# A change to a kernel

A Trainium2 kernel in raw Bass. Each change is traced through the code before it is run; then its result is given, and at the end why.

## The inputs

From the reference program:

~~~python
kernel_name = 'mk_gps_d1_gnn_r8_ff7e29'
~~~

The reference program's inputs, by name, type and shape:

~~~text
x: float32 [12500, 256]
src: int32 [200000]
dst: int32 [200000]
edge_weight: float32 [200000]
L0_gnn_weight: float32 [256, 256]
L0_mix_wq: float32 [256, 256]
L0_mix_wk: float32 [256, 256]
L0_mix_wv: float32 [256, 256]
L0_mix_wo: float32 [256, 256]
L0_mix_bo: float32 [256]
L0_mix_ln_k_g: float32 [64]
L0_mix_ln_k_b: float32 [64]
L0_mix_ln_v_g: float32 [64]
L0_mix_ln_v_b: float32 [64]
L0_ffn_ln_w: float32 [256]
L0_ffn_ln_b: float32 [256]
L0_ffn_W: float32 [256, 256]
L0_ffn_b: float32 [256]
~~~

## The kernel

This version passes the check below. Parts that the changes do not touch are left out, as marked.

~~~python
from contextlib import ExitStack
import concourse.bass as bass
from concourse import mybir
F32 = mybir.dt.float32
F32R = mybir.dt.float32r
I32 = mybir.dt.int32
U32 = mybir.dt.uint32
ALU = mybir.AluOpType
ACT = mybir.ActivationFunctionType
AX_X = mybir.AxisListType.X
N, D, E = 12500, 256, 200000
HEADS, HD = 4, 64
STEPS = 30
EPS = 1e-5
R = 125
TILES = N // R
KC = 17
CAP = KC * 128
PAIRS = 5
ROUND = 2 * PAIRS
ROUNDS = TILES // ROUND
SLOTS = 3 * PAIRS
TRIPS = STEPS // 3
NSLOT = ROUNDS * TRIPS * SLOTS
EARLY_G = 20
EARLY_X = 10
A_RING = 5
A_LOOPS = TILES // 2 // A_RING
KV_STEPS = 10
F_EDGES = 48 * (EARLY_G // 2 + 1)
K_RING = 5
LAST_B = TILES // KV_STEPS - 1
G_ROUNDS = (TILES - EARLY_G) // ROUND
UC = 125
BLOCKS, BLOCK = 125, 1600
def spread(n, steps):
    return [list(range(n * s // steps, n * (s + 1) // steps)) for s in range(steps)]
def grouped(counts):
    assert sum(counts) == KC
    return [list(range(sum(counts[:k]), sum(counts[:k + 1]))) for k in range(len(counts))]
class Plan:
    def __init__(self, steps, first, groups, hot_lag, mul_lag, tail):
        self.gather = [[] for _ in range(steps)]
        self.hot = [[] for _ in range(steps)]
        self.mul = [[] for _ in range(steps)]
        for k, chunks in enumerate(groups):
            self.gather[first + k] += chunks
            self.hot[first + k + hot_lag] += chunks
            self.mul[first + k + mul_lag] += chunks
        self.first = first
        self.copy, self.transpose, self.multiply, self.read = tail
F_GROUPS = grouped((2, 1, 2, 1, 2, 1, 2, 1, 2, 1, 2))
F_G = Plan(SLOTS, 0, F_GROUPS, 1, 2, (12, 13, 14, 14))
B_G = [Plan(KV_STEPS, 0, spread(KC, 4), 1, 1, (4, 5, 6, 6)), Plan(KV_STEPS, 4, spread(KC, 4), 1, 1, (8, 9, 9, 9))]
SPLIT = (3, 6, 9, 12)
X_BIAS, X_TRANSPOSE, X_MULTIPLY, X_STATS, X_MEAN, X_VAR, X_NORM = 0, 1, 3, 4, 5, 6, 8
def build(nc, x, src, dst, ew, w_gnn, wq, wk_t, wv_t, wo_t, bo, gk, bk, gv, bv, ln_w, ln_b, wf_t, bf, out):
    xn_d = nc.dram_tensor("xn_d", [N, D], F32).ap()
    x1a_d = nc.dram_tensor("x1a_d", [N, D], F32).ap()
    x1_d = nc.dram_tensor("x1_d", [N, D], F32).ap()
    h0_d = nc.dram_tensor("h0_d", [N, D], F32).ap()
    gen_d = nc.dram_tensor("gen_d", [N + R, D], F32).ap()
    def rows(t, tile, n=1):
        return t[bass.ds(tile * R, n * R), :].rearrange("(t p) f -> p t f", p=R)
    ctx = ExitStack()
    with ctx:
        def sb(name, shape, dt=F32):
            return ctx.enter_context(nc.sbuf_tensor(name, shape, dt))
        made = {}
        def S(name):
            if name not in made:
                made[name] = ctx.enter_context(nc.semaphore(name))
            return made[name]
# ... lines 74 to 78 left out
        lane_f = sb("lane_f", [128, 3])
        below = sb("below", [128, R])
        base_i = sb("base_i", [128, TILES], I32)
        base_f = sb("base_f", [128, TILES])
        minus_half = sb("minus_half", [128, 8])
        zeros = sb("zeros", [128, 2, D])
# ... lines 85 to 105 left out
        d_cmp = sb("d_cmp", [128, BLOCK])
        d_row = (d_blk, d_nxt)
        heads = sb("heads", [128, 128])
        p_t = sb("p_t", [128, 24])
        blk_i = sb("blk_i", [128, 2], I32)
        off_row = sb("off_row", [1, TILES + 4], I32)
        ok_col = sb("ok_col", [128, 2])
        u_src = sb("u_src", [128, 1], I32)
        u_dst = sb("u_dst", [128, 1], I32)
        u_w = sb("u_w", [128, 1])
        u_row = sb("u_row", [128, R], I32)
        u_eq = sb("u_eq", [128, R])
        u_low = sb("u_low", [128, R])
        u_t = sb("u_t", [128, 4])
        u_idx = sb("u_idx", [128, 1], I32)
        u_g = sb("u_g", [128, D])
        u_gw = sb("u_gw", [128, D])
        u_r = sb("u_r", [128, D])
        a_x = [sb(f"a_x{b}", [128, 2, D]) for b in range(A_RING)]
        a_n = [sb(f"a_n{b}", [128, 2, D]) for b in range(A_RING)]
        a_st = [sb(f"a_st{b}", [128, 2, 3]) for b in range(A_RING)]
        a_ve = [sb(f"a_ve{b}", [128, 2]) for b in range(A_RING)]
        a_rs = [sb(f"a_rs{b}", [128, 2]) for b in range(A_RING)]
        k_x = [sb(f"k_x{b}", [128, D]) for b in range(K_RING)]
        k_t = [sb(f"k_t{b}", [128, 2, R]) for b in range(2)]
        k_sq = sb("k_sq", [128, 2 * D])
        k_ss = sb("k_ss", [128, 8])
        k_sd = [sb(f"k_sd{b}", [128, 8]) for b in range(2)]
        eps_col = sb("eps_col", [128, 1])
# ... lines 135 to 150 left out
        g_u = sb("g_u", [128, D])
# ... lines 152 to 165 left out
        H = [sb(f"H{q}", [128, 2, D]) for q in range(PAIRS)]
        T = [sb(f"T{q}", [128, 2, D]) for q in range(PAIRS)]
        O = [sb(f"O{q}", [128, 2, D]) for q in range(PAIRS)]
# ... lines 169 to 176 left out
        banks = [ctx.enter_context(nc.psum_tensor(f"bank{b}", [128, 512], F32)) for b in range(8)]
        TR = banks[0:3]
        MM = banks[3:6]
        AGG = banks[6]
        XB = banks[7]
        K_TR, K_MM = banks[0:2], banks[3:5]
        K_ACC = [banks[2], banks[5]]
        dst_blocks = dst.rearrange("(b k) -> b k", k=BLOCK)
        block = ctx.enter_context(nc.Block())
        def carry(eng):
            eng.sem_inc(S("passed"), 1)
        def trips_of_f(eng, body):
            with eng.Fori(0, G_ROUNDS) as r:
                with eng.Fori(r * TRIPS, r * TRIPS + (TRIPS - 1)) as t:
                    body(t, r, False, True, True, False)
                body(r * TRIPS + (TRIPS - 1), r, True, True, True, False)
            for r in range(G_ROUNDS, ROUNDS):
                with eng.Fori(r * TRIPS, r * TRIPS + (TRIPS - 1)) as t:
                    body(t, r, False, False, r < ROUNDS - 1, False)
                body(r * TRIPS + TRIPS - 1, r, True, False, r < ROUNDS - 1, r == ROUNDS - 1)
        def splits(t, s):
            return t * len(SPLIT) + len([k for k in SPLIT if k <= s])
        def x_use(t, g):
            return t * 2 + EARLY_G if g else t + TILES
        def g_use(t):
            return t * 2 + (EARLY_G + 1)
        @block.sync
        def _(sp):
            sp.dma_start(d_blk[0:BLOCKS, :], dst_blocks).then_inc(S("dst_loaded"), 16)
            sp.wait_ge(S("dst_next_filled"), 1)
            sp.dma_start(d_nxt[0:BLOCKS - 1, :], dst[1:1 + (BLOCKS - 1) * BLOCK].rearrange("(b k) -> b k", k=BLOCK)).then_inc(S("dst_loaded"), 16)
            sp.dma_start(d_nxt[BLOCKS - 1:BLOCKS, 0:BLOCK - 1], dst[(BLOCKS - 1) * BLOCK + 1:E].unsqueeze(0)).then_inc(S("dst_loaded"), 16)
            for t, a in ((w_kv[:, :, 0:D], wk_t), (w_kv[:, :, D:2 * D], wv_t), (w_agg[:], w_gnn), (w_wq[:], wq),
                         (w_wo[:], wo_t), (w_raw[:], wf_t)):
                sp.dma_start(t, a.rearrange("(b p) n -> p b n", p=128)).then_inc(S("weights_loaded"), 16)
            sp.dma_start(c_row[:], bf.partition_broadcast(128)).then_inc(S("weights_loaded"), 16)
            sp.dma_start(bo_row[:], bo.partition_broadcast(128)).then_inc(S("weights_loaded"), 16)
            for b in range(2):
                sp.dma_start(lnw_c[:, b:b + 1], ln_w[b * 128:(b + 1) * 128].unsqueeze(1)).then_inc(S("weights_loaded"), 16)
                sp.dma_start(lnb_c[:, b:b + 1], ln_b[b * 128:(b + 1) * 128].unsqueeze(1)).then_inc(S("weights_loaded"), 16)
                sp.dma_start(gk_row[:, b * HD:(b + 1) * HD], gk.partition_broadcast(128)).then_inc(S("weights_loaded"), 16)
                sp.dma_start(bk_row[:, b * HD:(b + 1) * HD], bk.partition_broadcast(128)).then_inc(S("weights_loaded"), 16)
                sp.dma_start(gv_col[b * HD:(b + 1) * HD, :], gv.unsqueeze(1)).then_inc(S("weights_loaded"), 16)
                sp.dma_start(bv_col[b * HD:(b + 1) * HD, :], bv.unsqueeze(1)).then_inc(S("weights_loaded"), 16)
            def a_load(p, b):
                sp.dma_start(a_x[b][0:R], rows(x, p * 2, 2)).then_inc(S(f"a_loaded{b}"), 16)
            for b in range(A_RING):
                a_load(b, b)
            with sp.Fori(0, A_LOOPS - 1) as i:
                for b in range(A_RING):
                    sp.wait_ge(S("a_normed"), i * A_RING + (b + 1))
                    a_load(i * A_RING + (b + A_RING), b)
            sp.wait_ge(S("offsets_ready"), 1)
            n_u = sp.value_load(off_row[0:1, TILES:TILES + 1], min_val=1, max_val=E // UC)
            with sp.Fori(0, n_u) as i:
                sp.wait_ge(S("u_added"), i * 16)
                sp.dma_start(u_src[0:UC], src[bass.ds(i * UC, UC)].unsqueeze(1)).then_inc(S("u_loaded"), 16)
                sp.dma_start(u_dst[0:UC], dst[bass.ds(i * UC, UC)].unsqueeze(1)).then_inc(S("u_loaded"), 16)
                sp.dma_start(u_w[0:UC], ew[bass.ds(i * UC, UC)].unsqueeze(1)).then_inc(S("u_loaded"), 16)
                sp.dma_start(u_row[0:UC], dst[bass.ds(i * UC, UC)].partition_broadcast(UC)).then_inc(S("u_loaded"), 16)
            def g_load(j, e, before):
                if before is not None:
                    for c in range(KC):
                        sp.wait_ge(S(f"gathered{c}"), before * 16)
                    carry(sp)
                    sp.wait_ge(S("edge_scalars_ready"), before * 2)
                off = sp.value_load(off_row[0:1, bass.ds(j, 1)], min_val=0, max_val=E - CAP)
                for t, a in ((src_cur, src), (dst_cur, dst), (w_cur, ew)):
                    sp.dma_start(t[e][:], a[bass.ds(off, CAP)].rearrange("(p k) -> p k", k=KC)).then_inc(S(f"edges_loaded{e}"), 16)
            def g_rows(j):
                sp.wait_ge(S("messages_copied"), j)
                sp.dma_start(g_u[0:R], gen_d[bass.ds(j * R, R), :]).then_inc(S("g_rows_loaded"), 16)
                sp.wait_ge(S("g_done"), j)
                sp.dma_start(g_x[0:R], x[bass.ds(j * R, R), :]).then_inc(S("g_rows_loaded"), 16)
            def g_store(j):
                sp.wait_ge(S("g_done"), j + 1)
                sp.dma_start(x1a_d[bass.ds(j * R, R), :], g_out[0:R]).then_inc(S("g_stored"), 16)
            def x_load(i):
                sp.wait_ge(S("x_summed"), i)
                sp.wait_ge(S("g_stored"), i * 16 + (EARLY_X + 1) * 16)
                sp.dma_start(x_n[0:R], xn_d[bass.ds(i * R + EARLY_X * R, R), :]).then_inc(S("x_rows_loaded"), 16)
                sp.dma_start(x_a[0:R], x1a_d[bass.ds(i * R + EARLY_X * R, R), :]).then_inc(S("x_rows_loaded"), 16)
            def x_store(i):
                sp.wait_ge(S("x_summed"), i + 1)
                sp.dma_start(x1_d[bass.ds(i * R + EARLY_X * R, R), :], x_1[0:R]).then_inc(S("x_sum_stored"), 16)
                sp.wait_ge(S("x_normed"), i + 1)
                sp.dma_start(h0_d[bass.ds(i * R + EARLY_X * R, R), :], x_h[0:R]).then_inc(S("x_h_stored"), 16)
            def load_h(r, pairs):
                sp.wait_ge(S("h_next_used"), r * PAIRS)
                for q in pairs:
                    carry(sp)
                    sp.wait_ge(S("x_h_stored"), r * (ROUND * 16) + (q + 1) * 32)
                    sp.dma_start(h_next[q][0:R], rows(h0_d, r * ROUND + (ROUND + 2 * q), 2)).then_inc(S(f"h_next_loaded{q}"), 16)
            def load_x(r):
                sp.wait_ge(S("early_x_stored"), 16 * PAIRS)
                sp.wait_ge(S("out_ready"), r * PAIRS)
                carry(sp)
                sp.wait_ge(S("x_sum_stored"), r * (ROUND * 16))
                for q in range(PAIRS):
                    sp.dma_start(x_cur[q][0:R], rows(x1_d, r * ROUND + 2 * q, 2)).then_inc(S(f"x_cur_loaded{q}"), 16)
            for b in range(A_RING):
                sp.wait_ge(S(f"a_stored{b}"), 16 * A_LOOPS)
            sp.wait_ge(S("u_added"), n_u * 16)
            def k_load(t, b):
                sp.dma_start(k_x[b][0:R], xn_d[bass.ds(t * R, R), :]).then_inc(S(f"k_loaded{b}"), 16)
            for b in range(K_RING):
                k_load(b, b)
# ... lines 284 to 305 left out
            for q in range(PAIRS):
                sp.wait_ge(S("g_stored"), 16 * (2 * q + 2))
                sp.dma_start(T[q][0:R], rows(xn_d, 2 * q, 2)).then_inc(S(f"early_rows_loaded{q}"), 16)
                sp.dma_start(O[q][0:R], rows(x1a_d, 2 * q, 2)).then_inc(S(f"early_rows_loaded{q}"), 16)
            x_load(0)
            for q in range(PAIRS):
                sp.wait_ge(S("early_summed"), q + 1)
                sp.dma_start(rows(x1_d, 2 * q, 2), x_cur[q][0:R]).then_inc(S("early_x_stored"), 16)
            def f_trip(t, r, end, g, xx, last):
                if g:
# ... lines 316 to 329 left out
                if end:
                    for q in range(PAIRS):
                        sp.wait_ge(S("out_ready"), r * PAIRS + (q + 1))
                        sp.dma_start(rows(out, r * ROUND + 2 * q, 2), O[q][0:R]).then_inc(S(f"out_stored{q}"), 16)
            trips_of_f(sp, f_trip)
            for q in range(PAIRS):
                sp.wait_ge(S(f"out_stored{q}"), 16 * ROUNDS)
            sp.wait_ge(S("edges_loaded0"), F_EDGES + 48 * (TILES - EARLY_G))
            sp.wait_ge(S("zeroed"), 16 * (TILES // 2 + 1))
        @block.gpsimd
        def _(pool):
            pool.memset(d_nxt[:], 1 << 20).then_inc(S("dst_next_filled"), 1)
            pool.memset(ident[:], 0.0).then_inc(S("pool_own"), 1)
            pool.memset(below[:], 0.0).then_inc(S("pool_own"), 1)
            pool.iota(iota_i[:], pattern=[[1, R]], base=0, channel_multiplier=0).then_inc(S("iotas_made"), 1)
# ... lines 345 to 353 left out
            for k in range(2):
                pool.indirect_dma_start(d_row[k][0:TILES, :], None, dst_blocks,
                                        bass.IndirectOffsetOnAxis(ap=blk_i[0:TILES, k:k + 1], axis=0)).then_inc(S("blocks_gathered"), 16)
            def rstd(out_, var, n, after, value, done):
                pool.wait_ge(S(after), value)
                pool.tensor_tensor(out_, var, minus_half[0:R, 0:n], ALU.pow).then_inc(S(done), 1)
            with pool.Fori(0, A_LOOPS) as i:
                for b in range(A_RING):
                    rstd(a_rs[b][0:R], a_ve[b][0:R], 2, "a_variance", i * A_RING + (b + 1), "a_rstd")
            for b in range(A_RING):
                pool.wait_ge(S(f"a_stored{b}"), 16 * A_LOOPS)
            pool.wait_ge(S("zeroed"), 16 * (TILES // 2 + 1))
            pool.wait_ge(S("offsets_ready"), 1)
            n_u = pool.value_load(off_row[0:1, TILES:TILES + 1], min_val=1, max_val=E // UC)
            with pool.Fori(0, n_u) as i:
                pool.wait_ge(S("u_loaded"), i * 64 + 64)
                carry(pool)
                pool.indirect_dma_start(u_g[0:UC, :], None, xn_d,
                                        bass.IndirectOffsetOnAxis(ap=u_src[0:UC, 0:1], axis=0)).then_inc(S("u_gathered"), 16)
                pool.wait_ge(S("u_rows_ready"), i + 1)
                carry(pool)
# ... lines 375 to 377 left out
            def gather(j, c, e, loads):
                if c == 0:
                    pool.wait_ge(S(f"edges_loaded{e}"), loads)
                pool.wait_ge(S("chunks_multiplied"), j * KC + (c + 1))
                carry(pool)
                pool.indirect_dma_start(gat[c][:], None, xn_d, bass.IndirectOffsetOnAxis(ap=src_cur[e][:, c:c + 1], axis=0)).then_inc(S(f"gathered{c}"), 16)
            def b_trip(i, last):
                for s in range(KV_STEPS):
                    for g in range(2):
                        for c in B_G[g].gather[s]:
                            gather(i * 2 + g, c, g, i * 48 + 48)
# ... lines 389 to 393 left out
            def x_bias(i):
                pool.wait_ge(S("x_rows_loaded"), i * 32 + 32)
                pool.tensor_tensor(x_a[0:R], x_a[0:R], bo_row[0:R], ALU.add).then_inc(S("x_biased"), 1)
            def x_sum(i):
                pool.wait_ge(S("x_sum_stored"), i * 16)
                pool.wait_ge(S("x_normed"), i)
                pool.wait_ge(S("x_biased"), i + 1)
                pool.wait_ge(S("attention_copied"), i + 1)
                pool.tensor_tensor(x_1[0:R], x_r[0:R], x_a[0:R], ALU.add).then_inc(S("x_summed"), 1)
            def g_add_uncovered(j, t):
                pool.wait_ge(S("g_rows_loaded"), j * 32 + 32)
                pool.wait_ge(S("sums_copied"), t + 1)
                pool.tensor_tensor(g_agg[0:R], g_c[0:R], g_u[0:R], ALU.add).then_inc(S("messages_copied"), 1)
            def g_add_x(j, t):
                pool.wait_ge(S("g_stored"), j * 16)
                pool.wait_ge(S("relu_done"), t + 1)
                pool.tensor_tensor(g_out[0:R], g_r[0:R], g_x[0:R], ALU.add).then_inc(S("g_done"), 1)
            def x_rstd(i):
                rstd(x_rs[0:R], x_ve[0:R], 1, "x_variance", i + 1, "x_rstd")
            def f_rstd(n, q):
                rstd(rs[q][0:R], ve[q][0:R], 2, "variance", n + 1, "rstd")
# ... lines 415 to 430 left out
                        g_add_uncovered(t + EARLY_G, t)
                    if g and s == F_G.read:
                        g_add_x(t + EARLY_G, t)
            trips_of_f(pool, f_trip)
        @block.scalar
        def _(act):
            act.wait_ge(S("zeros_made"), 1)
            with act.Fori(0, TILES // 2) as i:
                act.dma_start(rows(gen_d, i * 2, 2), zeros[0:R]).then_inc(S("zeroed"), 16)
            act.dma_start(gen_d[N:N + R, :], zeros[0:R, 0, :]).then_inc(S("zeroed"), 16)
            with act.Fori(0, A_LOOPS) as i:
                for b in range(A_RING):
                    act.wait_ge(S("a_normed"), i * A_RING + (b + 1))
                    act.dma_start(rows(xn_d, i * (2 * A_RING) + 2 * b, 2), a_n[b][0:R]).then_inc(S(f"a_stored{b}"), 16)
            def xb_copy(v):
                act.wait_ge(S("xb_transposed"), v + 1)
                nc.scalar.activation(xb_t[:].rearrange("p b r -> p (b r)"), XB[:, 0:2 * R], ACT.Copy).then_inc(S("xb_copied"), 1)
            def x_copy(t, use):
                act.wait_ge(S("x_summed"), t)
                act.wait_ge(S("xb_multiplied"), use + 1)
                nc.scalar.activation(x_r[0:R], XB[0:R, 0:D], ACT.Copy).then_inc(S("attention_copied"), 1)
            def g_sums(j):
                act.wait_ge(S("chunks_multiplied"), j * KC + 2 * KC)
                nc.scalar.activation(g_c[0:R], AGG[0:R, 0:D], ACT.Copy).then_inc(S("sums_copied"), 1)
            def g_relu(t):
                act.wait_ge(S("xb_multiplied"), g_use(t) + 1)
                nc.scalar.activation(g_r[0:R], XB[0:R, 0:D], ACT.Relu).then_inc(S("relu_done"), 1)
            def k_copy(t, b):
                act.wait_ge(S("k_transposed"), t + 1)
                nc.scalar.activation(k_t[b][:].rearrange("p b r -> p (b r)"), K_TR[b][:, 0:2 * R], ACT.Copy).then_inc(S("k_copied"), 1)
            def k_square(t, b):
                act.wait_ge(S("k_projected"), t + 1)
                act.wait_ge(S("k_squares_summed"), t)
                nc.scalar.activation(k_sq[0:R], K_MM[b][0:R, :], ACT.Square).then_inc(S("k_squared"), 1)
                act.wait_ge(S("k_squares_summed"), t + 1)
                nc.scalar.activation(k_sd[b][0:R], k_ss[0:R], ACT.Sqrt, bias=eps_col[0:R, 0:1], scale=1.0 / HD).then_inc(S("k_deviation"), 1)
            k_copy(0, 0)
# ... lines 468 to 471 left out
            def b_trip(i, last):
                for s in range(KV_STEPS):
                    t = i * KV_STEPS + s
                    if not (last and s + 3 >= KV_STEPS):
                        k_copy(t + 3, (s + 3) % 2)
                    if not (last and s + 2 >= KV_STEPS):
                        k_square(t + 2, s % 2)
                    for g in range(2):
                        if B_G[g].transpose == s:
                            xb_copy(i * 2 + g)
# ... lines 482 to 484 left out
            for q in range(PAIRS):
                b = q % 3
                act.wait_ge(S("early_transposed"), q + 1)
                if q >= 3:
                    act.wait_ge(S("early_multiplied"), q - 2)
                nc.scalar.activation(v_t[b][:].rearrange("p t b r -> p (t b r)"), TR[b][:, 0:4 * R], ACT.Copy).then_inc(S("early_copied"), 1)
            def tanh(n, q):
                act.wait_ge(S("h_ready"), n + 1)
                nc.scalar.activation(T[q][0:R], H[q][0:R], ACT.Tanh).then_inc(S("tanh_done"), 1)
            def silu(n, q):
                act.wait_ge(S("u_done"), n + 1)
                nc.scalar.activation(T[q][0:R], T[q][0:R], ACT.Silu).then_inc(S("silu_done"), 1)
            def copy_t(n, b, split, multiplied):
                if multiplied is not None:
                    act.wait_ge(S("multiplied"), multiplied)
                act.wait_ge(S("transposed"), n + 1)
                nc.scalar.activation((v_high if split else v_t)[b][:].rearrange("p t b r -> p (t b r)"), TR[b][:, 0:4 * R], ACT.Copy).then_inc(S("transposed_copied"), 1)
            tanh(0, 0)
# ... lines 503 to 531 left out
        def _(dve):
            count = [0]
            def link(ins):
                count[0] += 1
                ins.then_inc(S("vector_own"), 1)
                dve.wait_ge(S("vector_own"), count[0])
            v = nc.vector
            v.memset(zeros[:], 0.0).then_inc(S("zeros_made"), 1)
            v.memset(ones[:], 1.0).then_inc(S("ones_made"), 1)
            v.memset(minus_half[:], -0.5).then_inc(S("vector_const"), 1)
            v.memset(eps_col[:], EPS).then_inc(S("vector_const"), 1)
            v.memset(k_sum[:], 0.0).then_inc(S("vector_const"), 1)
            v.memset(kv_t[:], 0.0).then_inc(S("vector_const"), 1)
            v.memset(p_t[:], 0.0).then_inc(S("vector_const"), 1)
            dve.wait_ge(S("iotas_made"), 4)
            v.tensor_copy(iota_f[:], iota_i[:]).then_inc(S("vector_const"), 1)
            v.tensor_copy(base_f[:], base_i[:]).then_inc(S("vector_const"), 1)
            v.tensor_copy(lane_f[:], lane_i[:]).then_inc(S("vector_const"), 1)
            dve.wait_ge(S("vector_const"), 8)
            dve.wait_ge(S("dst_loaded"), 48)
            dve.wait_ge(S("masks_made"), 2)
            link(v.tensor_copy(p_t[0:BLOCKS, 12:13], d_blk[0:BLOCKS, 0:1]))
            v.tensor_scalar(heads[0:BLOCKS, 0:BLOCKS], ident[0:BLOCKS, 0:BLOCKS], p_t[0:BLOCKS, 12:13], None, ALU.mult).then_inc(S("heads_ready"), 1)
            link(v.tensor_tensor(d_cmp[0:BLOCKS, :], d_nxt[0:BLOCKS, :], d_blk[0:BLOCKS, :], ALU.is_lt))
            link(v.tensor_reduce(p_t[0:BLOCKS, 9:10], d_cmp[0:BLOCKS, :], AX_X, ALU.add))
            dve.wait_ge(S("heads_spread"), 1)
            for k in range(2):
                link(v.tensor_scalar(d_cmp[0:TILES, 0:BLOCKS], XB[0:TILES, 0:BLOCKS], lane_f[0:TILES, 1 + k:2 + k], None, ALU.is_lt))
                link(v.tensor_reduce(p_t[0:TILES, k:k + 1], d_cmp[0:TILES, 0:BLOCKS], AX_X, ALU.add))
            link(v.tensor_scalar(p_t[0:TILES, 2:4], p_t[0:TILES, 0:2], -1.0, 0.0, ALU.add, ALU.max))
            v.tensor_copy(blk_i[0:TILES, :], p_t[0:TILES, 2:4]).then_inc(S("blocks_found"), 1)
            dve.wait_ge(S("blocks_gathered"), 32)
            for k in range(2):
                link(v.tensor_scalar(d_cmp[0:TILES, :], d_row[k][0:TILES, :], lane_f[0:TILES, 1 + k:2 + k], None, ALU.is_lt))
                link(v.tensor_reduce(p_t[0:TILES, 4 + k:5 + k], d_cmp[0:TILES, :], AX_X, ALU.add))
            link(v.scalar_tensor_tensor(out=p_t[0:TILES, 6:8], in0=p_t[0:TILES, 2:4], scalar=float(BLOCK), in1=p_t[0:TILES, 4:6], op0=ALU.mult, op1=ALU.add))
            link(v.tensor_tensor(p_t[0:TILES, 8:9], p_t[0:TILES, 7:8], p_t[0:TILES, 6:7], ALU.subtract))
            link(v.tensor_scalar(p_t[0:TILES, 8:9], p_t[0:TILES, 8:9], float(CAP), None, ALU.is_gt))
            link(v.tensor_tensor(p_t[0:BLOCKS, 9:10], p_t[0:BLOCKS, 9:10], p_t[0:BLOCKS, 8:9], ALU.add))
            link(v.tensor_scalar(p_t[0:TILES, 10:11], p_t[0:TILES, 6:7], float(E - CAP), None, ALU.min))
            v.tensor_scalar(heads[0:TILES, 0:TILES], ident[0:TILES, 0:TILES], p_t[0:TILES, 10:11], None, ALU.mult).then_inc(S("windows_ready"), 1)
            dve.wait_ge(S("windows_spread"), 1)
            v.tensor_copy(off_row[0:1, 0:TILES], XB[0:1, 128:128 + TILES]).then_inc(S("vector_own2"), 1)
            link(v.tensor_scalar(ok_col[:, 1:2], XB[:, 256:257], 1.0, None, ALU.min))
            link(v.tensor_scalar(ok_col[:, 0:1], ok_col[:, 1:2], -1.0, 1.0, ALU.mult, ALU.add))
            dve.wait_ge(S("vector_own2"), 1)
            v.tensor_scalar(off_row[0:1, TILES:TILES + 1], ok_col[0:1, 1:2], float(E // UC - 1), 1.0, ALU.mult, ALU.add).then_inc(S("offsets_ready"), 1)
            dve.wait_ge(S("weights_loaded"), 20 * 16)
            for b in range(2):
                heads_of = w_kv[:, b, :].rearrange("p (h d) -> p h d", d=HD)
                link(v.tensor_reduce(w_mean[:, b, :], heads_of, AX_X, ALU.add))
                link(v.tensor_scalar(w_mean[:, b, :], w_mean[:, b, :], 1.0 / HD, None, ALU.mult))
                v.tensor_tensor(heads_of, heads_of, w_mean[:, b, :].unsqueeze(2).broadcast_to([128, 8, HD]), ALU.subtract).then_inc(S("w_kv_ready"), 1)
            for b in range(2):
                link(v.tensor_scalar(w_ffn[:, b, :], w_raw[:, b, :], lnw_c[:, b:b + 1], None, ALU.mult))
# ... lines 587 to 589 left out
            for b in range(2):
                link(v.scalar_tensor_tensor(out=w_ffn[:, b, :], in0=AGG[:, 0:D], scalar=-1.0 / D, in1=w_ffn[:, b, :], op0=ALU.mult, op1=ALU.add))
            link(v.tensor_tensor(c_row[:], XB[:, 0:D], c_row[:], ALU.add))
            link(v.tensor_copy(w_high[:], w_ffn[:]))
            link(v.tensor_tensor(w_low[:], w_ffn[:], w_high[:], ALU.subtract))
            v.memset(p_t[:, 21:22], 0.0).then_inc(S("w_ffn_ready"), 1)
            def a_bn(i, b):
                dve.wait_ge(S(f"a_loaded{b}"), i * 16 + 16)
                v.bn_stats(a_st[b][0:R].rearrange("p t k -> p (t k)"), a_x[b][0:R].rearrange("p t f -> p f t")).then_inc(S("a_stats"), 1)
            def a_var(i, b):
                dve.wait_ge(S("a_stats"), i * A_RING + (b + 1))
                v.tensor_scalar(a_ve[b][0:R], a_st[b][0:R, :, 2], 1.0 / D, EPS, ALU.mult, ALU.add).then_inc(S("a_variance"), 1)
            def a_norm(i, b):
                dve.wait_ge(S("a_rstd"), i * A_RING + (b + 1))
                dve.wait_ge(S(f"a_stored{b}"), i * 16)
                for t in range(2):
                    last = v.tensor_scalar(a_n[b][0:R, t, :], a_x[b][0:R, t, :], a_st[b][0:R, t, 1:2], a_rs[b][0:R, t:t + 1], ALU.subtract, ALU.mult)
                last.then_inc(S("a_normed"), 1)
            a_bn(0, 0)
            a_var(0, 0)
            def a_loop(i, last):
                for b in range(A_RING):
                    if b < A_RING - 1:
                        a_bn(i, b + 1)
                        a_var(i, b + 1)
                    elif not last:
                        a_bn(i + 1, 0)
                        a_var(i + 1, 0)
                    a_norm(i, b)
            with dve.Fori(0, A_LOOPS - 1) as i:
                a_loop(i, False)
            a_loop(A_LOOPS - 1, True)
            dve.wait_ge(S("offsets_ready"), 1)
            n_u = dve.value_load(off_row[0:1, TILES:TILES + 1], min_val=1, max_val=E // UC)
            with dve.Fori(0, n_u) as i:
                def u_link(ins, step):
                    ins.then_inc(S("u_own"), 1)
                    dve.wait_ge(S("u_own"), i * 9 + step)
                dve.wait_ge(S("u_loaded"), i * 64 + 64)
                u_link(v.tensor_copy(u_t[0:UC, 0:1], u_dst[0:UC]), 1)
                u_link(v.tensor_scalar(u_t[0:UC, 1:2], u_w[0:UC], ok_col[0:UC, 1:2], None, ALU.mult), 2)
                u_link(v.tensor_scalar(u_eq[0:UC], u_row[0:UC], u_t[0:UC, 0:1], None, ALU.is_equal), 3)
                u_link(v.tensor_tensor(u_low[0:UC], u_eq[0:UC], below[0:UC], ALU.mult), 4)
                u_link(v.tensor_reduce(u_t[0:UC, 2:3], u_low[0:UC], AX_X, ALU.max), 5)
                u_link(v.tensor_tensor(u_t[0:UC, 3:4], lane_f[0:UC, 0:1], u_t[0:UC, 0:1], ALU.subtract), 6)
                u_link(v.tensor_tensor(u_t[0:UC, 3:4], u_t[0:UC, 3:4], u_t[0:UC, 2:3], ALU.mult), 7)
                u_link(v.tensor_tensor(u_t[0:UC, 3:4], u_t[0:UC, 3:4], u_t[0:UC, 0:1], ALU.add), 8)
                u_link(v.tensor_copy(u_idx[0:UC], u_t[0:UC, 3:4]), 9)
                dve.wait_ge(S("u_gathered"), i * 16 + 16)
                v.tensor_scalar(u_gw[0:UC], u_g[0:UC], u_t[0:UC, 1:2], None, ALU.mult).then_inc(S("u_weighted"), 1)
                dve.wait_ge(S("u_multiplied"), i + 1)
                v.tensor_copy(u_r[0:UC], XB[0:UC, 0:D]).then_inc(S("u_rows_ready"), 1)
            def g_scalars(j, e, loads):
                dve.wait_ge(S(f"edges_loaded{e}"), loads)
                dve.wait_ge(S("hot_ready"), j * KC)
                v.tensor_scalar(d_loc[:], dst_cur[e][:], base_f[:, bass.ds(j, 1)], None, ALU.subtract).then_inc(S("edge_scalars_ready"), 1)
                v.tensor_scalar(w_loc[:], w_cur[e][:], ok_col[:, 0:1], None, ALU.mult).then_inc(S("edge_scalars_ready"), 1)
            def g_hot(j, c):
                if c == 0:
                    dve.wait_ge(S("edge_scalars_ready"), j * 2 + 2)
                dve.wait_ge(S("chunks_multiplied"), j * KC + (c + 1))
                v.tensor_scalar(hot[c][:], iota_f[:], d_loc[:, c:c + 1], w_loc[:, c:c + 1], ALU.is_equal, ALU.mult).then_inc(S("hot_ready"), 1)
            def g_copy(j):
                dve.wait_ge(S("g_rows_loaded"), j * 32 + 32)
                dve.wait_ge(S("chunks_multiplied"), j * KC + 2 * KC)
                v.tensor_tensor(g_agg[0:R], AGG[0:R, 0:D], g_u[0:R], ALU.add).then_inc(S("messages_copied"), 1)
            def g_read(j, use):
                dve.wait_ge(S("g_stored"), j * 16)
                dve.wait_ge(S("xb_multiplied"), use + 1)
                v.scalar_tensor_tensor(out=g_out[0:R], in0=XB[0:R, 0:D], scalar=0.0, in1=g_x[0:R], op0=ALU.max, op1=ALU.add).then_inc(S("g_done"), 1)
            def k_stats(t):
                dve.wait_ge(S("k_squared"), t + 1)
                v.tensor_reduce(k_ss[0:R], k_sq[0:R].rearrange("p (h d) -> p h d", d=HD), AX_X, ALU.add).then_inc(S("k_squares_summed"), 1)
# ... lines 663 to 719 left out
            def x_stats(i):
                dve.wait_ge(S("x_summed"), i + 1)
                v.bn_stats(x_st[0:R], x_1[0:R]).then_inc(S("x_stats"), 1)
            def x_mean(i):
                dve.wait_ge(S("x_stats"), i + 1)
                carry(dve)
                v.bn_aggr(x_mv[0:R], x_st[0:R]).then_inc(S("x_mean"), 1)
            def x_var(i):
                dve.wait_ge(S("x_mean"), i + 1)
                v.tensor_scalar(x_ve[0:R], x_mv[0:R, 1:2], EPS, None, ALU.add).then_inc(S("x_variance"), 1)
            def x_norm(i):
                dve.wait_ge(S("x_h_stored"), i * 16)
                dve.wait_ge(S("x_rstd"), i + 1)
                v.tensor_scalar(x_h[0:R], x_1[0:R], x_mv[0:R, 0:1], x_rs[0:R, 0:1], ALU.subtract, ALU.mult).then_inc(S("x_normed"), 1)
            def early_norm(q):
                dve.wait_ge(S("early_rstd"), q + 1)
                for t in range(2):
                    last = v.tensor_scalar(H[q][0:R, t, :], x_cur[q][0:R, t, :], st[q][0:R, t, 1:2], rs[q][0:R, t:t + 1], ALU.subtract, ALU.mult)
                last.then_inc(S("h_ready"), 1)
# ... lines 739 to 741 left out
            for q in range(PAIRS):
# ... lines 743 to 745 left out
                dve.wait_ge(S("early_summed"), q + 1)
                v.bn_stats(st[q][0:R].rearrange("p t k -> p (t k)"), x_cur[q][0:R].rearrange("p t f -> p f t")).then_inc(S("early_stats"), 1)
                dve.wait_ge(S("early_stats"), q + 1)
                v.tensor_scalar(ve[q][0:R], st[q][0:R, :, 2], 1.0 / D, EPS, ALU.mult, ALU.add).then_inc(S("early_variance"), 1)
                if q >= 1:
                    early_norm(q - 1)
            early_norm(PAIRS - 1)
            def f_sum(n, q):
                dve.wait_ge(S("tanh_done"), n + 1)
                v.scalar_tensor_tensor(out=T[q][0:R], in0=T[q][0:R], scalar=0.01, in1=H[q][0:R], op0=ALU.mult, op1=ALU.add).then_inc(S("u_done"), 1)
            def f_stats(n, q):
                dve.wait_ge(S("silu_done"), n + 1)
                v.bn_stats(st[q][0:R].rearrange("p t k -> p (t k)"), T[q][0:R].rearrange("p t f -> p f t")).then_inc(S("stats"), 1)
            def f_var(n, q):
                dve.wait_ge(S("stats"), n + 1)
                v.tensor_scalar(ve[q][0:R], st[q][0:R, :, 2], 1.0 / D, EPS, ALU.mult, ALU.add).then_inc(S("variance"), 1)
            def f_low(n, b):
                dve.wait_ge(S("transposed_copied"), n + 1)
                v.tensor_tensor(v_low[b][:].rearrange("p t b r -> p (t b r)"), TR[b][:, 0:4 * R], v_high[b][:].rearrange("p t b r -> p (t b r)"), ALU.subtract).then_inc(S("low_ready"), 1)
            def f_scale(n, q, b):
                dve.wait_ge(S("rstd"), n + 1)
                dve.wait_ge(S("multiplied"), n + 1)
                for t in range(2):
                    last = v.scalar_tensor_tensor(out=H[q][0:R, t, :], in0=MM[b][0:R, t * D:(t + 1) * D], scalar=rs[q][0:R, t:t + 1],
                                                  in1=c_row[0:R], op0=ALU.mult, op1=ALU.add)
                last.then_inc(S("h_ready"), 1)
# ... lines 772 to 828 left out
        def _(pe):
# ... lines 830 to 832 left out
            pe.wait_ge(S("heads_ready"), 1)
            mm(XB[:, 0:BLOCKS], ones[0:BLOCKS, :], heads[0:BLOCKS, 0:BLOCKS], start=True, stop=True).then_inc(S("heads_spread"), 1)
            pe.wait_ge(S("windows_ready"), 1)
            mm(XB[:, 128:128 + TILES], ones[0:TILES, :], heads[0:TILES, 0:TILES], start=True, stop=True)
            mm(XB[:, 256:257], ones[0:BLOCKS, :], p_t[0:BLOCKS, 9:10], start=True, stop=True).then_inc(S("windows_spread"), 1)
            pe.wait_ge(S("w_scaled"), 1)
            pe.wait_ge(S("offsets_ready"), 1)
            for b in range(2):
                mm(AGG[:, 0:D], ones[:], w_ffn[:, b, :], start=b == 0, stop=b == 1)
# ... lines 842 to 846 left out
            with pe.Fori(0, n_u) as i:
                pe.wait_ge(S("u_weighted"), i + 1)
                mm(XB[0:UC, 0:D], u_eq[0:UC, 0:UC], u_gw[0:UC, :], start=True, stop=True).then_inc(S("u_multiplied"), 1)
            pe.wait_ge(S("u_rows_ready"), n_u)
            def g_chunk(j, c):
                pe.wait_ge(S(f"gathered{c}"), j * 16 + 16)
                pe.wait_ge(S("hot_ready"), j * KC + (c + 1))
                if c == 0:
                    pe.wait_ge(S("messages_copied"), j)
                mm(AGG[0:R, 0:D], hot[c][:], gat[c][:], start=c == 0, stop=c == KC - 1).then_inc(S("chunks_multiplied"), 1)
            def xb_transpose(rows_, gs, xs):
                if gs is not None:
                    pe.wait_ge(S("g_done"), gs)
                if xs is not None:
                    pe.wait_ge(S("x_summed"), xs)
                for b in range(2):
                    last = tp(XB[:, b * R:(b + 1) * R], rows_[0:R, b * 128:(b + 1) * 128], ident[0:R, 0:R])
                last.then_inc(S("xb_transposed"), 1)
            def xb_multiply(w, use):
                pe.wait_ge(S("xb_copied"), use + 1)
                for b in range(2):
                    last = mm(XB[0:R, 0:D], xb_t[:, b, :], w[:, b, :], start=b == 0, stop=b == 1)
                last.then_inc(S("xb_multiplied"), 1)
            def g_transpose(j, gs, xs):
                pe.wait_ge(S("messages_copied"), j + 1)
                xb_transpose(g_agg, gs, xs)
            def x_transpose(i, gs, xs):
                pe.wait_ge(S("x_rows_loaded"), i * 32 + 32)
                xb_transpose(x_n, gs, xs)
            def k_transpose(loads, s):
                b, c = s % 2, s % K_RING
                pe.wait_ge(S(f"k_loaded{c}"), loads * 16)
                for h in range(2):
                    last = tp(K_TR[b][:, h * R:(h + 1) * R], k_x[c][0:R, h * 128:(h + 1) * 128], ident[0:R, 0:R])
                last.then_inc(S("k_transposed"), 1)
            def k_project(t, b, normed):
                pe.wait_ge(S("k_copied"), t + 1)
                if normed is not None:
                    pe.wait_ge(S("k_normed"), normed)
                for h in range(2):
                    last = mm(K_MM[b][0:R, :], k_t[b][:, h, :], w_kv[:, h, :], start=h == 0, stop=h == 1)
                last.then_inc(S("k_projected"), 1)
            def k_outer(t, b, first, final):
                pe.wait_ge(S("k_normed"), t + 1)
                for hp in range(2):
                    last = mm(K_ACC[hp][:, 0:128], k_n[b][0:R, D + hp * 128:D + (hp + 1) * 128], k_n[b][0:R, hp * 128:(hp + 1) * 128],
                              start=first, stop=final)
                last.then_inc(S("k_outer_done"), 1)
# ... lines 895 to 936 left out
            def early_transpose(q):
                pe.wait_ge(S(f"early_rows_loaded{q}"), 32)
                if q >= 3:
                    pe.wait_ge(S("early_copied"), q - 2)
                for t in range(2):
                    for h in range(2):
                        last = tp(TR[q % 3][:, (t * 2 + h) * R:(t * 2 + h + 1) * R], T[q][0:R, t, h * 128:(h + 1) * 128], ident[0:R, 0:R])
                last.then_inc(S("early_transposed"), 1)
# ... lines 945 to 955 left out
            def f_transpose(n, q, b):
                pe.wait_ge(S("silu_done"), n + 1)
                for t in range(2):
                    for h in range(2):
                        last = tp(TR[b][:, (t * 2 + h) * R:(t * 2 + h + 1) * R], T[q][0:R, t, h * 128:(h + 1) * 128], ident[0:R, 0:R])
                last.then_inc(S("transposed"), 1)
# ... lines 962 to 999 left out
_INS = ["x", "src", "dst", "ew", "w_gnn", "wq", "wk_t", "wv_t", "wo_t", "bo", "gk", "bk", "gv", "bv", "ln_w", "ln_b", "wf_t", "bf"]
def kernel(**inputs):
# ... lines 1002 to 1014 left out
    for name in _INS:
        t = _np.ascontiguousarray(laid[name])
        arrays[f"in_{name}"] = t
        args.append(nc.dram_tensor(f"in_{name}", t.shape, _mybir.dt.from_np(t.dtype), kind="ExternalInput").ap())
    args.append(nc.dram_tensor("out_rows", (N, D), _mybir.dt.float32, kind="ExternalOutput").ap())
# ... lines 1020 to 1023 left out
~~~

## The check

Each version is built for the chip and then run in the instruction-level simulator with its race detector on. The run must end, and the outputs must be finite and agree with the reference within bounds. A version can fail by a data race, a semaphore race, a deadlock, NaN or inf, wrong values, a read of memory that it has not written, or a refusal by the build. The simulator fills memory that was never written with NaN and refuses most reads of bytes that still belong to an earlier tile. The race detector takes semaphore waits and drains, with what follows from them, as order. Queue order serves between TensorE's matmuls and transposes, except in the row-tile case below; on another engine it does not order a compute instruction's write after an earlier compute instruction's read, whatever the distance. It also counts as data races, when nothing orders them, two engines on one PSUM bank and 32-partition quadrant, reads included; two matmuls from different row tiles of one tiling mode into one bank and quadrant; and two Pool instructions in which different Q7 cores both read or both write the same 16 partitions, the cores being counted from each operand's start partition. A wait on an engine's compute instruction covers its earlier compute instructions. Most reads of SBUF or PSUM bytes last written under another tensor's name are refused, padding included.

## Change 1, to the kernel above

~~~diff
--- before.py
+++ after.py
@@ -109,6 +109,7 @@
         p_t = sb("p_t", [128, 24])
         blk_i = sb("blk_i", [128, 2], I32)
         off_row = sb("off_row", [1, TILES + 4], I32)
+        gen_row = sb("gen_row", [1, TILES], I32)
         ok_col = sb("ok_col", [128, 2])
         u_src = sb("u_src", [128, 1], I32)
         u_dst = sb("u_dst", [128, 1], I32)
@@ -125,6 +126,7 @@
         a_n = [sb(f"a_n{b}", [128, 2, D]) for b in range(A_RING)]
         a_st = [sb(f"a_st{b}", [128, 2, 3]) for b in range(A_RING)]
         a_ve = [sb(f"a_ve{b}", [128, 2]) for b in range(A_RING)]
+        a_sh = [sb(f"a_sh{b}", [128, 2]) for b in range(A_RING)]
         a_rs = [sb(f"a_rs{b}", [128, 2]) for b in range(A_RING)]
         k_x = [sb(f"k_x{b}", [128, D]) for b in range(K_RING)]
         k_t = [sb(f"k_t{b}", [128, 2, R]) for b in range(2)]
@@ -206,6 +208,10 @@
             sp.wait_ge(S("dst_next_filled"), 1)
             sp.dma_start(d_nxt[0:BLOCKS - 1, :], dst[1:1 + (BLOCKS - 1) * BLOCK].rearrange("(b k) -> b k", k=BLOCK)).then_inc(S("dst_loaded"), 16)
             sp.dma_start(d_nxt[BLOCKS - 1:BLOCKS, 0:BLOCK - 1], dst[(BLOCKS - 1) * BLOCK + 1:E].unsqueeze(0)).then_inc(S("dst_loaded"), 16)
+            def a_load(p, b):
+                sp.dma_start(a_x[b][0:R], rows(x, p * 2, 2)).then_inc(S(f"a_loaded{b}"), 16)
+            for b in range(A_RING):
+                a_load(b, b)
             for t, a in ((w_kv[:, :, 0:D], wk_t), (w_kv[:, :, D:2 * D], wv_t), (w_agg[:], w_gnn), (w_wq[:], wq),
                          (w_wo[:], wo_t), (w_raw[:], wf_t)):
                 sp.dma_start(t, a.rearrange("(b p) n -> p b n", p=128)).then_inc(S("weights_loaded"), 16)
@@ -218,14 +224,15 @@
                 sp.dma_start(bk_row[:, b * HD:(b + 1) * HD], bk.partition_broadcast(128)).then_inc(S("weights_loaded"), 16)
                 sp.dma_start(gv_col[b * HD:(b + 1) * HD, :], gv.unsqueeze(1)).then_inc(S("weights_loaded"), 16)
                 sp.dma_start(bv_col[b * HD:(b + 1) * HD, :], bv.unsqueeze(1)).then_inc(S("weights_loaded"), 16)
-            def a_load(p, b):
-                sp.dma_start(a_x[b][0:R], rows(x, p * 2, 2)).then_inc(S(f"a_loaded{b}"), 16)
-            for b in range(A_RING):
-                a_load(b, b)
+            def a_store(i, b):
+                sp.wait_ge(S("a_normed"), i * A_RING + (b + 1))
+                sp.dma_start(rows(xn_d, i * (2 * A_RING) + 2 * b, 2), a_n[b][0:R]).then_inc(S(f"a_stored{b}"), 16)
             with sp.Fori(0, A_LOOPS - 1) as i:
                 for b in range(A_RING):
-                    sp.wait_ge(S("a_normed"), i * A_RING + (b + 1))
+                    a_store(i, b)
                     a_load(i * A_RING + (b + A_RING), b)
+            for b in range(A_RING):
+                a_store(A_LOOPS - 1, b)
             sp.wait_ge(S("offsets_ready"), 1)
             n_u = sp.value_load(off_row[0:1, TILES:TILES + 1], min_val=1, max_val=E // UC)
             with sp.Fori(0, n_u) as i:
@@ -245,7 +252,8 @@
                     sp.dma_start(t[e][:], a[bass.ds(off, CAP)].rearrange("(p k) -> p k", k=KC)).then_inc(S(f"edges_loaded{e}"), 16)
             def g_rows(j):
                 sp.wait_ge(S("messages_copied"), j)
-                sp.dma_start(g_u[0:R], gen_d[bass.ds(j * R, R), :]).then_inc(S("g_rows_loaded"), 16)
+                row = sp.value_load(gen_row[0:1, bass.ds(j, 1)], min_val=0, max_val=N - R)
+                sp.dma_start(g_u[0:R], gen_d[bass.ds(row, R), :]).then_inc(S("g_rows_loaded"), 16)
                 sp.wait_ge(S("g_done"), j)
                 sp.dma_start(g_x[0:R], x[bass.ds(j * R, R), :]).then_inc(S("g_rows_loaded"), 16)
             def g_store(j):
@@ -335,7 +343,6 @@
             for q in range(PAIRS):
                 sp.wait_ge(S(f"out_stored{q}"), 16 * ROUNDS)
             sp.wait_ge(S("edges_loaded0"), F_EDGES + 48 * (TILES - EARLY_G))
-            sp.wait_ge(S("zeroed"), 16 * (TILES // 2 + 1))
         @block.gpsimd
         def _(pool):
             pool.memset(d_nxt[:], 1 << 20).then_inc(S("dst_next_filled"), 1)
@@ -362,9 +369,11 @@
                     rstd(a_rs[b][0:R], a_ve[b][0:R], 2, "a_variance", i * A_RING + (b + 1), "a_rstd")
             for b in range(A_RING):
                 pool.wait_ge(S(f"a_stored{b}"), 16 * A_LOOPS)
-            pool.wait_ge(S("zeroed"), 16 * (TILES // 2 + 1))
             pool.wait_ge(S("offsets_ready"), 1)
+            n_zero = pool.value_load(off_row[0:1, TILES + 1:TILES + 2], min_val=1, max_val=TILES // 2)
             n_u = pool.value_load(off_row[0:1, TILES:TILES + 1], min_val=1, max_val=E // UC)
+            pool.wait_ge(S("zeroed"), n_zero * 16 + 16)
+            carry(pool)
             with pool.Fori(0, n_u) as i:
                 pool.wait_ge(S("u_loaded"), i * 64 + 64)
                 carry(pool)
@@ -434,14 +443,21 @@
             trips_of_f(pool, f_trip)
         @block.scalar
         def _(act):
-            act.wait_ge(S("zeros_made"), 1)
-            with act.Fori(0, TILES // 2) as i:
-                act.dma_start(rows(gen_d, i * 2, 2), zeros[0:R]).then_inc(S("zeroed"), 16)
-            act.dma_start(gen_d[N:N + R, :], zeros[0:R, 0, :]).then_inc(S("zeroed"), 16)
+            def a_norm(i, b):
+                act.wait_ge(S("a_shifts"), i * A_RING + (b + 1))
+                act.wait_ge(S(f"a_stored{b}"), i * 16)
+                for t in range(2):
+                    last = nc.scalar.activation(a_n[b][0:R, t, :], a_x[b][0:R, t, :], ACT.Identity, bias=a_sh[b][0:R, t:t + 1], scale=a_rs[b][0:R, t:t + 1])
+                last.then_inc(S("a_normed"), 1)
             with act.Fori(0, A_LOOPS) as i:
                 for b in range(A_RING):
-                    act.wait_ge(S("a_normed"), i * A_RING + (b + 1))
-                    act.dma_start(rows(xn_d, i * (2 * A_RING) + 2 * b, 2), a_n[b][0:R]).then_inc(S(f"a_stored{b}"), 16)
+                    a_norm(i, b)
+            act.wait_ge(S("zeros_made"), 1)
+            act.dma_start(gen_d[N:N + R, :], zeros[0:R, 0, :]).then_inc(S("zeroed"), 16)
+            act.wait_ge(S("offsets_ready"), 1)
+            n_zero = act.value_load(off_row[0:1, TILES + 1:TILES + 2], min_val=1, max_val=TILES // 2)
+            with act.Fori(0, n_zero) as i:
+                act.dma_start(rows(gen_d, i * 2, 2), zeros[0:R]).then_inc(S("zeroed"), 16)
             def xb_copy(v):
                 act.wait_ge(S("xb_transposed"), v + 1)
                 nc.scalar.activation(xb_t[:].rearrange("p b r -> p (b r)"), XB[:, 0:2 * R], ACT.Copy).then_inc(S("xb_copied"), 1)
@@ -547,7 +563,7 @@
             v.tensor_copy(iota_f[:], iota_i[:]).then_inc(S("vector_const"), 1)
             v.tensor_copy(base_f[:], base_i[:]).then_inc(S("vector_const"), 1)
             v.tensor_copy(lane_f[:], lane_i[:]).then_inc(S("vector_const"), 1)
-            dve.wait_ge(S("vector_const"), 8)
+            dve.wait_ge(S("vector_const"), 9)
             dve.wait_ge(S("dst_loaded"), 48)
             dve.wait_ge(S("masks_made"), 2)
             link(v.tensor_copy(p_t[0:BLOCKS, 12:13], d_blk[0:BLOCKS, 0:1]))
@@ -560,6 +576,29 @@
                 link(v.tensor_reduce(p_t[0:TILES, k:k + 1], d_cmp[0:TILES, 0:BLOCKS], AX_X, ALU.add))
             link(v.tensor_scalar(p_t[0:TILES, 2:4], p_t[0:TILES, 0:2], -1.0, 0.0, ALU.add, ALU.max))
             v.tensor_copy(blk_i[0:TILES, :], p_t[0:TILES, 2:4]).then_inc(S("blocks_found"), 1)
+            def a_bn(i, b):
+                dve.wait_ge(S(f"a_loaded{b}"), i * 16 + 16)
+                v.bn_stats(a_st[b][0:R].rearrange("p t k -> p (t k)"), a_x[b][0:R].rearrange("p t f -> p f t")).then_inc(S("a_stats"), 1)
+            def a_var(i, b):
+                dve.wait_ge(S("a_stats"), i * A_RING + (b + 1))
+                v.tensor_scalar(a_ve[b][0:R], a_st[b][0:R, :, 2], 1.0 / D, EPS, ALU.mult, ALU.add).then_inc(S("a_variance"), 1)
+            def a_shift(i, b):
+                dve.wait_ge(S("a_rstd"), i * A_RING + (b + 1))
+                v.scalar_tensor_tensor(out=a_sh[b][0:R], in0=a_st[b][0:R, :, 1], scalar=-1.0, in1=a_rs[b][0:R], op0=ALU.mult, op1=ALU.mult).then_inc(S("a_shifts"), 1)
+            a_bn(0, 0)
+            a_var(0, 0)
+            def a_loop(i, last):
+                for b in range(A_RING):
+                    if b < A_RING - 1:
+                        a_bn(i, b + 1)
+                        a_var(i, b + 1)
+                    elif not last:
+                        a_bn(i + 1, 0)
+                        a_var(i + 1, 0)
+                    a_shift(i, b)
+            with dve.Fori(0, A_LOOPS - 1) as i:
+                a_loop(i, False)
+            a_loop(A_LOOPS - 1, True)
             dve.wait_ge(S("blocks_gathered"), 32)
             for k in range(2):
                 link(v.tensor_scalar(d_cmp[0:TILES, :], d_row[k][0:TILES, :], lane_f[0:TILES, 1 + k:2 + k], None, ALU.is_lt))
@@ -575,7 +614,9 @@
             link(v.tensor_scalar(ok_col[:, 1:2], XB[:, 256:257], 1.0, None, ALU.min))
             link(v.tensor_scalar(ok_col[:, 0:1], ok_col[:, 1:2], -1.0, 1.0, ALU.mult, ALU.add))
             dve.wait_ge(S("vector_own2"), 1)
-            v.tensor_scalar(off_row[0:1, TILES:TILES + 1], ok_col[0:1, 1:2], float(E // UC - 1), 1.0, ALU.mult, ALU.add).then_inc(S("offsets_ready"), 1)
+            link(v.tensor_scalar(off_row[0:1, TILES:TILES + 1], ok_col[0:1, 1:2], float(E // UC - 1), 1.0, ALU.mult, ALU.add))
+            link(v.tensor_scalar(gen_row[:], base_f[0:1, :], ok_col[0:1, 1:2], None, ALU.mult))
+            v.tensor_scalar(off_row[0:1, TILES + 1:TILES + 2], ok_col[0:1, 1:2], float(TILES // 2 - 1), 1.0, ALU.mult, ALU.add).then_inc(S("offsets_ready"), 1)
             dve.wait_ge(S("weights_loaded"), 20 * 16)
             for b in range(2):
                 heads_of = w_kv[:, b, :].rearrange("p (h d) -> p h d", d=HD)
@@ -593,48 +634,23 @@
             link(v.tensor_copy(w_high[:], w_ffn[:]))
             link(v.tensor_tensor(w_low[:], w_ffn[:], w_high[:], ALU.subtract))
             v.memset(p_t[:, 21:22], 0.0).then_inc(S("w_ffn_ready"), 1)
-            def a_bn(i, b):
-                dve.wait_ge(S(f"a_loaded{b}"), i * 16 + 16)
-                v.bn_stats(a_st[b][0:R].rearrange("p t k -> p (t k)"), a_x[b][0:R].rearrange("p t f -> p f t")).then_inc(S("a_stats"), 1)
-            def a_var(i, b):
-                dve.wait_ge(S("a_stats"), i * A_RING + (b + 1))
-                v.tensor_scalar(a_ve[b][0:R], a_st[b][0:R, :, 2], 1.0 / D, EPS, ALU.mult, ALU.add).then_inc(S("a_variance"), 1)
-            def a_norm(i, b):
-                dve.wait_ge(S("a_rstd"), i * A_RING + (b + 1))
-                dve.wait_ge(S(f"a_stored{b}"), i * 16)
-                for t in range(2):
-                    last = v.tensor_scalar(a_n[b][0:R, t, :], a_x[b][0:R, t, :], a_st[b][0:R, t, 1:2], a_rs[b][0:R, t:t + 1], ALU.subtract, ALU.mult)
-                last.then_inc(S("a_normed"), 1)
-            a_bn(0, 0)
-            a_var(0, 0)
-            def a_loop(i, last):
-                for b in range(A_RING):
-                    if b < A_RING - 1:
-                        a_bn(i, b + 1)
-                        a_var(i, b + 1)
-                    elif not last:
-                        a_bn(i + 1, 0)
-                        a_var(i + 1, 0)
-                    a_norm(i, b)
-            with dve.Fori(0, A_LOOPS - 1) as i:
-                a_loop(i, False)
-            a_loop(A_LOOPS - 1, True)
             dve.wait_ge(S("offsets_ready"), 1)
             n_u = dve.value_load(off_row[0:1, TILES:TILES + 1], min_val=1, max_val=E // UC)
             with dve.Fori(0, n_u) as i:
                 def u_link(ins, step):
                     ins.then_inc(S("u_own"), 1)
-                    dve.wait_ge(S("u_own"), i * 9 + step)
+                    dve.wait_ge(S("u_own"), i * 10 + step)
                 dve.wait_ge(S("u_loaded"), i * 64 + 64)
                 u_link(v.tensor_copy(u_t[0:UC, 0:1], u_dst[0:UC]), 1)
                 u_link(v.tensor_scalar(u_t[0:UC, 1:2], u_w[0:UC], ok_col[0:UC, 1:2], None, ALU.mult), 2)
                 u_link(v.tensor_scalar(u_eq[0:UC], u_row[0:UC], u_t[0:UC, 0:1], None, ALU.is_equal), 3)
                 u_link(v.tensor_tensor(u_low[0:UC], u_eq[0:UC], below[0:UC], ALU.mult), 4)
                 u_link(v.tensor_reduce(u_t[0:UC, 2:3], u_low[0:UC], AX_X, ALU.max), 5)
-                u_link(v.tensor_tensor(u_t[0:UC, 3:4], lane_f[0:UC, 0:1], u_t[0:UC, 0:1], ALU.subtract), 6)
-                u_link(v.tensor_tensor(u_t[0:UC, 3:4], u_t[0:UC, 3:4], u_t[0:UC, 2:3], ALU.mult), 7)
-                u_link(v.tensor_tensor(u_t[0:UC, 3:4], u_t[0:UC, 3:4], u_t[0:UC, 0:1], ALU.add), 8)
-                u_link(v.tensor_copy(u_idx[0:UC], u_t[0:UC, 3:4]), 9)
+                u_link(v.tensor_scalar(u_t[0:UC, 2:3], u_t[0:UC, 2:3], ok_col[0:UC, 0:1], None, ALU.max), 6)
+                u_link(v.tensor_tensor(u_t[0:UC, 3:4], lane_f[0:UC, 0:1], u_t[0:UC, 0:1], ALU.subtract), 7)
+                u_link(v.tensor_tensor(u_t[0:UC, 3:4], u_t[0:UC, 3:4], u_t[0:UC, 2:3], ALU.mult), 8)
+                u_link(v.tensor_tensor(u_t[0:UC, 3:4], u_t[0:UC, 3:4], u_t[0:UC, 0:1], ALU.add), 9)
+                u_link(v.tensor_copy(u_idx[0:UC], u_t[0:UC, 3:4]), 10)
                 dve.wait_ge(S("u_gathered"), i * 16 + 16)
                 v.tensor_scalar(u_gw[0:UC], u_g[0:UC], u_t[0:UC, 1:2], None, ALU.mult).then_inc(S("u_weighted"), 1)
                 dve.wait_ge(S("u_multiplied"), i + 1)
~~~

### Trace

1. The diff, in order.
 - New `gen_row` [1, TILES] I32 and `a_sh{b}` [128, 2].
 - SP: the first five `a_load` calls move ahead of the weight loads. SP takes over the stores of `a_n` into `xn_d` (`a_store`, semaphores `a_stored{b}`).
 - SP: `g_rows` reads `gen_d` at a row taken from `gen_row`. The final wait on `zeroed` is removed.
 - Pool: the fixed wait on `zeroed` becomes `n_zero * 16 + 16`, with `n_zero` from `off_row[TILES + 1]`.
 - ACT: it now computes `a_norm` from `a_sh` and `a_rs`. The zeroing DMAs come after it and number `n_zero + 1`.
 - DVE: the wait on `vector_const` goes from 8 to 9.
 - DVE: the row-statistics loop moves up behind `blocks_found`, with `a_shift` in place of `a_norm`. `gen_row` and `off_row[TILES + 1]` are written. The old loop is removed.
 - DVE: the uncovered loop has 10 links instead of 9, with one added `ALU.max`.

2. Space and shapes. `gen_row` costs 400 bytes and the five `a_sh` tiles 8 bytes each, so growth is small. `off_row` has 104 columns, so index 101 is inside it. `gen_row` holds at most 99 * 125 = 12375 = N - R, and a read of 125 rows from there ends at 12500, inside `gen_d`'s 12625 rows.

3. The early loads. Does `a_load(b, b)` before the weights disturb anything? It writes only `a_x[b]` and raises `a_loaded{b}` to 16. `a_bn(0, b)` waits for `0 * 16 + 16`. No count changes.

4. The ring, first trip. DVE `a_bn(0, 0)` raises `a_stats` to 1, and `a_var` waits for 1. Pool waits `a_variance` >= 1 and gives `a_rstd` 1. DVE `a_shift` waits for that and gives `a_shifts` 1. ACT waits `a_shifts` >= 1, writes `a_n[0]` and gives `a_normed` 1. SP waits for 1, stores, then reloads `a_x[0]`. Could the reload overtake a reader? `a_normed` covers both ACT reads, and through `a_shifts` and `a_stats` it covers DVE's read too.

5. The ring, middle trip i = 5, b = 2. `a_bn` waits `a_loaded2` >= 96, which is the sixth load, issued after `a_normed` >= 4 * 5 + 3 = 23. That is ACT's reading of `a_rs[2]` and `a_sh[2]` on trip 4, behind DVE's `a_shifts` 23. So rewriting `a_st[2]`, `a_ve[2]`, `a_rs[2]` and `a_sh[2]` follows their readers. ACT waits `a_stored2` >= 80, the five earlier stores, before it rewrites `a_n[2]`. The last trip i = 9: `a_store(9, b)` makes each `a_stored{b}` 160 = 16 * A_LOOPS, the value SP and Pool wait for.

6. Operands of `a_norm`. The result is `scale * in + bias`, with the bias -mean * rstd from `a_shift`. The Trainium skill (ScalarE: Activation LUTs) gives ACTIVATE exactly this affine form and accepts [128,1] pointer operands for scale and bias. All are in SBUF.

7. Does the move of the loop create a cycle with Pool? Pool issues its gather of blocks before its rstd loop, and that gather needs `blocks_found`, which DVE gives just before `a_bn(0, 0)`. So the loop itself closes no circle, provided DVE gets to `blocks_found`.

8. Does DVE get there? The gate in front is `dve.wait_ge(S("vector_const"), 9)`. The increments before it on DVE are:
 - memsets of `minus_half`, `eps_col`, `k_sum`, `kv_t`, `p_t`: 5;
 - copies to `iota_f`, `base_f`, `lane_f`: 3.

 The sum is 8. `zeros` and `ones` raise `zeros_made` and `ones_made`, not this semaphore. The hunk replaces one line by one and adds no instruction above it. The new tensors `gen_row` and `a_sh` get no memset anywhere in the diff.

9. Could a ninth increment come from elsewhere? The stretch from `def _(dve):` to the wait is printed whole. The printed lines of SP, Pool, ACT and PE never raise `vector_const`. Some Pool and PE lines are left out, but the diff leaves them as they were. With a foreign increment among them that nothing orders with DVE's increments or with the wait, the old wait for 8 could have been met by seven DVE increments and that one, a mixture the race check would flag in the passing version. A later DVE increment could not help, since DVE is blocked in order at this wait. The count most likely stays at 8.

10. What follows from 8 < 9. DVE never issues the `link` that fills `p_t[0:BLOCKS, 12:13]`, nor `heads_ready`, so PE stays at `pe.wait_ge(S("heads_ready"), 1)`. `blocks_found` and `a_variance` stay 0, so Pool cannot proceed to its rstd results. `a_shifts` stays 0, so ACT stays in its first `a_norm`. `a_normed` stays 0, so SP stays in its first `a_store` after its initial loads. Every engine is stopped.

11. The remaining places. Link order: `off_row[TILES]` and `gen_row` are each linked before the instruction that raises `offsets_ready`, so a reader waiting for it sees all three writes. With no overflow, the flag is 0: `n_zero` is 1 and `gen_row` is all 0, so SP reads rows 0 to 124, zeroed by the single pass over 250 rows. With the flag 1, `n_zero` is 50 and `gen_row` is `base_f`, which covers all rows.

12. The uncovered pass with flag 0: `ok_col[:, 0:1]` is 1, so `ALU.max` makes `u_t[:, 2:3]` 1 and the index becomes the lane's own value, by (lane - dst) * 1 + dst. This diverts all its rows away from the target index. The definition of `lane_f` column 0 is in lines left out. The ten steps match `i * 10 + step`: trip 0 ends at 10, trip 1 starts at 11.

13. Zeroing count. One tail DMA plus `n_zero` gives 16 + 16 * `n_zero`, equal to Pool's wait. It is the full total, so no partial completion can satisfy it.

14. Weighing. The reworked ring, the gated zeroing and the new index all close on their own counts. The wait for 9 against eight increments is met early, on every schedule, before any of those paths runs. The forecast is a hang with DVE blocked at `vector_const` and the other four engines waiting behind it.

Verdict before the run: it deadlocks (chance of passing: 3 in 100).

### Result

The version deadlocked.

~~~text
DeadlockException: Deadlock detected!
simulate(): machine quiescent with 17 timeline(s) still parked — deadlock:
  The program has branches, so an instruction said to be still to come may never run.
  Core 0: DVE is stuck at I-3526 (EventSemaphore, just before kernel.py:569): vector_const (Sem219) is 8 and must be >= 9. Everything found on this core that adds to it has run; DVE I-3523 (TensorCopy, kernel.py:565) is the last in program order.
  Core 0: PE is stuck at I-5894 (Matmult, kernel.py:850): heads_ready (Sem221) is 0 and must be >= 1. DVE I-3529 (TensorScalarPtr, kernel.py:570) would add 1, but comes 2 instructions after I-3526, where DVE is stuck.
  Core 0: PL is stuck at I-1146 (RegisterMove, just before kernel.py:362): blocks_found (Sem180) is 0 and must be >= 1. DVE I-3545 (TensorCopy, kernel.py:578) would add 1, but comes 11 instructions after I-3526, where DVE is stuck.
  Core 0: ACT is stuck at I-2374 (RegisterAlu, just before kernel.py:450): a_shifts (Sem198) is 0 and must be >= 1. DVE I-3570 (TensorScalarPtr, kernel.py:587) would add 1, but comes 21 instructions after I-3526, where DVE is stuck; 9 more instructions would add to it.
  Core 0: SP is stuck at I-8484 (FusedRegOps, just before kernel.py:229): a_normed (Sem108) is 0 and must be >= 1. ACT I-2377 (Activation, kernel.py:450) would add 1, 
~~~

## Trying a fix

Step 8 found this fault: vector_const (Sem219) stands at 8, the five memsets plus three copies, while DVE waits for 9 at I-3526. The message says every increment has run. The repair must make the wait equal 8; no added instruction needs a ninth increment.

~~~diff
--- before.py
+++ after.py
@@ -564,5 +564,5 @@
             v.tensor_copy(base_f[:], base_i[:]).then_inc(S("vector_const"), 1)
             v.tensor_copy(lane_f[:], lane_i[:]).then_inc(S("vector_const"), 1)
-            dve.wait_ge(S("vector_const"), 9)
+            dve.wait_ge(S("vector_const"), 8)
             dve.wait_ge(S("dst_loaded"), 48)
             dve.wait_ge(S("masks_made"), 2)
~~~

With 8 the wait counts all eight earlier increments, so DVE reaches heads_ready, blocks_found and the moved loop, and the other four engines follow. No space or count is added. The risk is a fault hidden behind the hang: the moved statistics loop, the zeroed count or the uncovered index. Their printed counts close: a_stored ends at 160, zeroed at n_zero * 16 + 16, and u_own takes ten steps. A pass is likely. Chance of passing: 93 in 100.

The patched version passed the check.

The patched version passed, so the wait for 8 is met and no further fault showed for the check's inputs; it was not run on a chip. The patch cures the fault: the threshold equals the increments ahead of it, all eight constant writes stay covered, and nothing of the reworked ring, the gated zeroing or the new index is given up. The printed lines show no second wait on `vector_const` to mend.

## Why change 1 failed

The rule is that a wait needs enough increments that can run before it. It follows from the count in the code, and the run bears it out. Before the change the threshold equalled the number of producers ahead of it, which protected these lines.

A chip would be harmed too (not run): the Trainium skill's page on debugging hangs names an unsatisfiable set of semaphore waits as a cause of kernel hangs.

The trace in hindsight. The forecast was right, and step 8 decided it. Step 9's doubt about a ninth increment in left-out lines is settled by the message, which finds no further adder. Step 10's chain holds on every engine. Step 12 rests on left-out lines for `lane_f` and for the scatter that uses `u_idx`. The deadlocked run did not reach the paths of steps 11 to 13. The patched version kept them and passed, which supports those steps in the simulator for the check's inputs only. A run takes one value of the overflow flag, so it does not test what steps 11 and 12 say of the other value.

To carry over. When a change alters the threshold of a semaphore wait, or adds, removes or moves an increment that it counts, add up every increment that can run before that wait, counting only those that name this semaphore, and compare the sum with the new number.
